# A change to a kernel

A Trainium2 kernel in raw Bass. Each change is traced through the code before it is run; then its result is given, and at the end why.

## The inputs

The reference program's inputs, by name, type and shape:

~~~text
x: float32 [8, 256, 64, 64]
L0_conv_w_qkv: float32 [768, 256, 1, 1]
L0_conv_w_dw: float32 [768, 1, 5, 5]
L0_conv_w_pw: float32 [768, 8, 1, 1]
L0_conv_w_proj: float32 [256, 512, 1, 1]
L0_conv_bn_gamma: float32 [256]
L0_conv_bn_beta: float32 [256]
L0_conv_bn_mean: float32 [256]
L0_conv_bn_var: float32 [256]
L0_ffn_gate_w: float32 [256, 8]
L0_ffn_gate_b: float32 [8]
L0_ffn_w1: float32 [8, 256, 1024]
L0_ffn_b1: float32 [8, 1024]
L0_ffn_w2: float32 [8, 1024, 256]
L0_ffn_b2: float32 [8, 256]
~~~

## The kernel

This version passes the check below. Parts that the changes do not touch are left out, as marked.

~~~python
import concourse.bass as bass
from concourse import mybir
from contextlib import ExitStack
B, CH, HW = 8, 256, 64
NTOK = HW * HW
KC = CH // 128
TILE = 512
NT = NTOK // TILE
BLK = 4
POS = BLK * BLK
NB = HW // BLK
GRID = NB + 1
GG = GRID * GRID
NGRID = POS * GG
NTRT = -(-NGRID // 128)
NTR = -(-NTRT // 4)
NCHUNK = 6
NG = 16
CHUNKS = [("k", 0), ("v", 0), ("k", 1), ("v", 1), ("q", 0), ("q", 1)]
FIRST_Q = 4
NPAIR = NG // 2
AHEAD = 4
HALVES = ((0, 0), (0, 1), (1, 0))
NE, CAP, FF = 8, 5120, 1024
FT = FF // 128
NSLOT = NE * CAP
TOKENS = B * NTOK
QUADS = TOKENS // TILE
NSB = CAP // TILE
# ... lines 30 to 36 stand in the diff
class Ring:
    def __init__(self, size, keys):
        self.size, self.at = size, {k: (n % size, n // size) for n, k in enumerate(keys)}
        assert len(keys) % size == 0
        self.per = len(keys) // size
    def __getitem__(self, key):
        return self.at[key]
def nothing(*_):
    pass
def hold(eng, sem, value):
    eng.wait_ge(sem, value)
    eng.nop(nofuse=True)
# ... lines 49 to 105 left out
def psum_rings():
    main, turn = [], []
    layer_norm(dict(mu=lambda u: main.append(("mu", u)), norm=lambda u: main.append(("norm", u)),
                    var=nothing, root=nothing, recip=nothing))
    image(dict(ln=nothing, recip=nothing, prep=nothing, out=nothing, vka=nothing,
               qkv=lambda t: main.extend(("qkv", t, w) for w in range(NT)),
               tr=lambda t: turn.extend(("tr", t, m) for m in range(NTR)),
# ... lines 113 to 124 stand in the diff
    ALU, ACT, AX = mybir.AluOpType, mybir.ActivationFunctionType, mybir.AxisListType
    G, T = psum_rings()
    with ExitStack() as ctx:
        def sb(name, shape, dt=f32):
            return ctx.enter_context(nc.sbuf_tensor(name, shape, dt))
        def under(*specs):
            with ExitStack() as shared:
                return [shared.enter_context(nc.sbuf_tensor(*spec)) for spec in specs]
        def sem(name):
            return ctx.enter_context(nc.semaphore(name))
        xt = [sb(f"xt{i}", [128, KC, TILE]) for i in range(2)]
        xn = sb("xn", [128, KC, NTOK])
# ... lines 137 to 161 stand in the diff
        bnr = sb("bnr", [128, 4, CH])
        gate = sb("gate", [128, KC, NE])
        gate_b = sb("gate_b", [128, NE])
        carry = sb("carry", [128, NE])
        small = sb("small", [128, 2, 4, 24])
        stat = sb("stat", [128, 2, 4, 16])
        sidx = sb("sidx", [128, 4, 4], u32)
        con = sb("con", [128, NCON])
# ... lines 170 to 175 stand in the diff
        std = [kt[0:8, i * 256:(i + 1) * 256] for i in range(2)]
# ... lines 177 to 182 stand in the diff
        sq = [cif[:, 2048 + i * 1024:3072 + i * 1024].rearrange("p (k n) -> p k n", k=KC) for i in range(2)]
# ... lines 184 to 190 stand in the diff
        Kb = ctx.enter_context(nc.psum_tensor("K0", [128, 512], f32))
        Sb = [Kb, Vb[0]]
        g_full = [sem(f"g_full{i}") for i in range(3)]
        g_out = [sem(f"g_out{i}") for i in range(3)]
        t_full = [sem(f"t_full{i}") for i in range(2)]
        t_out = [sem(f"t_out{i}") for i in range(2)]
# ... lines 197 to 202 stand in the diff
        begin_at_1 = [*g_out, *t_out, *v_out]
        prime = sb("prime", [128, 10, NE])
        xt_in = [sem(f"xt_in{i}") for i in range(2)]
        sq_done = sem("sq_done")
        ss_done, root_done, inv_done = sem("ss_done"), sem("root_done"), sem("inv_done")
        ci_in = [sem(f"ci_in{g}") for g in range(NG)]
        dwt_in = [sem(f"dwt_in{i}") for i in range(2)]
        toep_done = sem("toep_done")
        toep_high, toep_split = sem("toep_high"), sem("toep_split")
# ... lines 212 to 223 left out
        def full(eng, b, key):
            bank, n = G[key]
            eng.wait_ge(g_full[bank], b * G.per + n + 1)
            return Gb[bank], g_out[bank]
        def tfull(eng, b, key):
            bank, n = T[key]
            eng.wait_ge(t_full[bank], b * T.per + n + 1)
            return Tb[bank], t_out[bank]
        def emptied(eng, b, key):
            bank, n = G[key]
            hold(eng, g_out[bank], b * G.per + n + 2)
# ... lines 235 to 240 stand in the diff
            return xn[:, :, :].rearrange("p k (s n) -> p k s n", s=POS)[:, :, :, 32 * u:32 * u + 32]
        def grid_view(w):
            qy, pair = w // 2, w % 2
# ... lines 244 to 247 left out
        @block.sync
        def _(sp):
            loads = [(con[:, :], D["con"]), (wq[:, :, :, :], D["wq"]), (wp[:, :, :], D["wp"]), (pwt[:, :, :, :], D["pw"]),
# ... lines 251 to 257 stand in the diff
            for i, first in enumerate([*qe_out, *y1_out]):
                sp.dma_start(prime[:, i, :], D["gate_b"].to_broadcast([128, NE])).then_inc(first, 16)
            with sp.Fori(0, B) as b:
# ... lines 261 to 268 left out
                def load_dwt(t_):
                    if t_ < 2:
                        hold(sp, toep_done, b * 96 + 1)
# ... lines 272 to 291 stand in the diff
                                     qe[:, g % 4, :]).then_inc(qe_out[g % 4], 16)
                load_x(("ln", 0))
                load_x(("ln", 1))
                load_dwt(0)
# ... lines 296 to 314 stand in the diff
                    emptied(sp, b, ("proj", u, 0))
                    emptied(sp, b, ("proj", u, 1))
                    sp.dma_start(D["y1"][bass.ds(b * NTOK + u * TILE, TILE), :].rearrange("(j p) d -> p j d", p=128),
# ... lines 318 to 323 left out
        def _(pool):
            for first in [*begin_at_1, k_out, toep_done, carried]:
                pool.sem_inc(first, 1)
            for i, first in enumerate(sc_out):
# ... lines 328 to 334 stand in the diff
            nc.gpsimd.memset(eps[:, 0:1], 1e-6).then_inc(setup, 1)
            nc.gpsimd.memset(eps[:, 1:2], 1e-5).then_inc(setup, 1)
            nc.gpsimd.memset(eps[:, 2:3], 1e-15).then_inc(setup, 1)
            hold(pool, w_in, W_IN)
            hold(pool, zfill, 16 * (NSLOT // 512))
# ... lines 340 to 350 stand in the diff
                for u in range(NT):
                    hold(pool, sidx_done, b * 8 + u + 1)
                    for j in range(4):
                        nc.gpsimd.indirect_dma_start(
                            out=D["slots"], out_offset=bass.IndirectOffsetOnAxis(ap=sidx[:, u % 4, j:j + 1], axis=0),
                            in_=tn[u % 4][:, j, :], in_offset=None,
                            bounds_check=NSLOT - 1, oob_is_err=False).then_inc(sc_out[u % 4], 16)
# ... lines 358 to 360 left out
        def _(pe):
            def bank(b, key):
                i, n = G[key]
                pe.wait_ge(g_out[i], b * G.per + n + 1)
                return Gb[i], g_full[i]
            def tbank(b, key):
                i, n = T[key]
                pe.wait_ge(t_out[i], b * T.per + n + 1)
                return Tb[i], t_full[i]
            mm = nc.tensor.matmul
            pe.sem_inc(conv_done, 16)
            pe.wait_ge(w_in, W_IN)
            pe.wait_ge(setup, 8 + 4)
            with pe.Fori(0, B) as b:
                def mu(u):
# ... lines 376 to 378 left out
                    for k in range(KC):
                        last = mm(o[:, :], mean_w[:, :], xt[s][:, k, :], start=k == 0, stop=k == 1)
                    last.then_inc(done, 1)
                def var(u):
# ... lines 383 to 385 left out
                    for h in range(2):
                        at = 7 - (2 * (u % 4) + h)
                        for k in range(KC):
                            last = mm(Sb[u // 4][0:8, 0:256], c_["row7"][:, at:at + 8], sq[u % 2][:, k, 256 * h:256 * h + 256],
                                      start=u % 4 + h + k == 0, stop=u % 4 + h + k == 5)
                    last.then_inc(ss_done, 1)
                def norm(u):
# ... lines 393 to 395 left out
                    for h in range(2):
                        r = 2 * (u % 4) + h
                        last = mm(o[:, 256 * h:256 * h + 256], ident[0:8, r:r + 1].to_broadcast([8, 128]), std[u // 4],
# ... lines 399 to 404 left out
                def qkv(t_):
# ... lines 406 to 408 left out
                    for w in range(NT):
                        o, done = bank(b, ("qkv", t_, w))
                        for k in range(KC):
                            last = mm(o[:, :], wq[:, k, t_, :], xn[:, k, w * TILE:(w + 1) * TILE],
                                      start=k == 0, stop=k == 1)
                        last.then_inc(done, 1)
                def tr(t_):
                    kind, h = CHUNKS[t_]
                    grid_ready(pe, b, t_)
                    def own_vk(m4):
                        i, n = T[("tr", t_, m4)]
                        pe.wait_ge(t_out[i], b * T.per + n + 2)
                        for j, m, n_ in tiles_of(m4):
                            last = mm(Kb[:, 0:129], ktn[0:n_, m, :], vt[0:n_, m4 % 2, j, :], start=m == 0, stop=m == NTRT - 1)
                        if m4 == NTR - 1:
                            last.then_inc(k_full, 1)
# ... lines 425 to 427 left out
                    for m4 in range(NTR):
                        o, done = tbank(b, ("tr", t_, m4))
                        for j, m, n_ in tiles_of(m4):
                            last = nc.tensor.transpose(o[0:n_, 128 * j:128 * j + 128], flat[:, 128 * m:128 * m + n_], ident)
                        last.then_inc(done, 1)
# ... lines 433 to 436 left out
                def conv(t_, half):
                    for g in range(8 * half, 8 * half + 8):
                        n = NG * t_ + g
                        i = (n // 2) % 2
                        if g % 2 == 0:
                            pe.wait_ge(in_split, b * 48 + n // 2 + 1)
                            pe.wait_ge(toep_split, b * 48 + n // 2 + 1)
                            pe.wait_ge(v_out[i], b * 24 + n // 4 + 1)
                        o = Vb[i]
                        at = 256 * (g % 2)
# ... lines 447 to 455 stand in the diff
                            turn_conv(t_, g // 2 - 1)
                def turn_conv(t_, p):
                    n = NG * t_ + 2 * p
                    pe.wait_ge(v_out[(n // 2) % 2], b * 24 + n // 4 + 2)
                    o, done = tbank(b, ("ct", t_, p))
                    for i in range(4):
                        last = nc.tensor.transpose(o[:, 128 * i:128 * i + 128],
                                                   qe[:, (2 * p + i // 2) % 4, 128 * (i % 2):128 * (i % 2) + 128], ident)
                    last.then_inc(done, 1)
                def vka(h):
                    pe.wait_ge(k_out, b * 4 + 2 * h + 2)
                    for p in (6, 7):
                        i, n = T[("ct", 2 * h + 1, p)]
                        pe.wait_ge(t_out[i], b * T.per + n + 2)
                    for m in range(32):
                        hf, s = m // POS, m % POS
                        last = mm(Kb[:, 0:129], kta[:, hf, s, :], vta[:, hf, s, :], start=m == 0, stop=m == 31)
                    last.then_inc(k_full, 1)
                def out():
                    for i in range(4):
                        pe.wait_ge(qe_out[i], b * 128 + 128 + 16)
                    pe.wait_ge(k_out, b * 4 + 5)
# ... lines 478 to 487 stand in the diff
                        mm(o[:, :], vk[:, c, :], tile_of(c, s), start=True, stop=True).then_inc(done, 1)
                        if c == 0:
# ... lines 490 to 495 stand in the diff
                    pe.wait_ge(xt_in[sl], (b * XT.per + n) * 16 + 16)
                    for i in range(2):
                        o, done = bank(b, ("proj", s, i))
                        for j in range(2):
                            at = (2 * i + j) * 128
# ... lines 501 to 503 left out
                            for k in range(KC):
                                last = mm(oo[:, 128 * k:128 * k + 128], xt[sl][:, k, at:at + 128], ident,
                                          start=False, stop=k == 1)
                        last.then_inc(done, 1)
                def turn(s):
                    pe.wait_ge(tn_done, b * NT + s + 1)
                    for k in range(KC):
                        o, done = tbank(b, ("tn", s, k))
# ... lines 512 to 537 stand in the diff
        def pairs_ahead(t_, p):
            n = NPAIR * t_ + p
            last = NPAIR * (FIRST_Q if t_ < FIRST_Q else NCHUNK)
            return [n + 1] if n + 1 < last else [], [n + AHEAD] if n + AHEAD < last else []
        def conv_evacuation(eng, b, t_, half, mine, relu, copy, split):
            kind, h = CHUNKS[t_]
            for p in range(4 * half, 4 * half + 4):
# ... lines 545 to 552 left out
                eng.wait_ge(conv_done, b * 96 + n + 2 + 16)
                if kind != "q" and p >= 2:
                    j, m = T[("ct", t_, p - 2)]
                    eng.wait_ge(t_full[j], b * T.per + m + 1)
                elif kind != "q" and t_ > 0 or t_ == 4 and p < 2:
                    j, m = T[("ct", t_ - 1, 6 + p)]
                    eng.wait_ge(t_full[j], b * T.per + m + 1)
# ... lines 560 to 578 left out
        def _(act):
            A = nc.scalar.activation
            act.wait_ge(zset, 1)
            for i in range(NSLOT * CH // (128 * 1024)):
                act.dma_start(D["slots"][i * 512:(i + 1) * 512, :].rearrange("(p r) d -> p (r d)", p=128),
                              zero).then_inc(zfill, 16)
            act.wait_ge(setup, 8)
            act.wait_ge(bn_eps, 1)
            A(bnr[:, 3, :], bnr[:, 3, :], ACT.Sqrt, bias=eps[:, 1:2]).then_inc(bn_sd, 1)
            with act.Fori(0, B) as b:
                def relu(dst, src, done):
                    A(dst, src, ACT.Relu).then_inc(done, 1)
# ... lines 591 to 594 left out
                def mu(u):
# ... lines 596 to 598 left out
                    A(sq[u % 2].rearrange("p k (s n) -> p k s n", s=POS), block_rows(u), ACT.Square).then_inc(sq_done, 1)
                def root(half):
                    act.wait_ge(ss_done, b * NT + 4 * half + 4)
                    A(std[half], Sb[half][0:8, 0:256], ACT.Sqrt, bias=eps[0:8, 0:1]).then_inc(root_done, 1)
                def ln():
                    layer_norm(dict(mu=mu, var=nothing, root=root, recip=nothing, norm=nothing))
                def qkv(t_):
                    kind, h = CHUNKS[t_]
                    for w in range(0, NT, 2):
# ... lines 608 to 623 stand in the diff
                            act.wait_ge(ci_in[g + i], b * 96 + 16 * (t_ + 1))
                        A(conv_hi[t_ >= FIRST_Q][:, g:g + 2, :, :], conv_in[:, g:g + 2, :, :].bitcast(f32), ACT.Copy)\
                            .then_inc(in_high, 1)
# ... lines 627 to 632 stand in the diff
                        o, done = tfull(act, b, ("tr", t_, m4))
                        o = o[:, :].rearrange("p (j c) -> p j c", j=4)
                        n, rows = len(tiles_of(m4)), tiles_of(m4)[-1][2]
                        if CHUNKS[t_][0] == "k":
                            relu(ktn[0:rows, 4 * m4:4 * m4 + n, :], o[0:rows, 0:n, :], done)
# ... lines 638 to 647 stand in the diff
                            emptied(act, b, ("inv", s, c - 2))
                        elif s:
                            emptied(act, b, ("inv", s - 1, c + 2))
                        o, done = full(act, b, ("num", s, c))
                        A(num[c % 2], o[:, :], ACT.Copy).then_inc(done, 1)
                def proj(s):
                    act.wait_ge(var_done, b * NT + s + 1)
                    A(stat[:, s % 2, :, 8:9], stat[:, s % 2, :, 7:8], ACT.Sqrt, bias=eps[:, 1:2]).then_inc(sd_done, 1)
                def turn(s):
                    for k in range(KC):
                        o, done = tfull(act, b, ("tn", s, k))
                        A(tnt[:, k, :], o[:, :], ACT.Copy).then_inc(done, 1)
                image(dict(ln=ln, qkv=qkv, tr=tr, prep=prep, out=nothing, vka=nothing, den=dens, attend=attend, proj=proj,
                           turn=turn, logit=nothing, recip=nothing, rank=nothing, flush=lambda t_: turned(act, b, t_, 7, 0, copy),
                           conv=lambda t_, half: conv_evacuation(act, b, t_, half, 0, relu, copy, split)))
        @block.vector
        def _(dve):
# ... lines 665 to 671 left out
            dve.wait_ge(setup, 8)
# ... lines 673 to 675 left out
            link0(V.tensor_tensor(bnr[:, 0, :], bnr[:, 0, :], bnr[:, 3, :], ALU.mult))
            link0(V.tensor_tensor(bnr[:, 2, :], bnr[:, 2, :], bnr[:, 0, :], ALU.mult))
# ... lines 678 to 684 stand in the diff
                def link(ins):
                    here[0] += 1
# ... lines 687 to 694 left out
                def mu(u):
                    s, n = XT[("ln", u)]
                    dve.wait_ge(xt_in[s], (b * XT.per + n) * 16 + 16)
# ... lines 698 to 705 left out
                def inverse(half):
                    dve.wait_ge(root_done, b * 2 + half + 1)
                    V.reciprocal(std[half], std[half]).then_inc(inv_done, 1)
                def norm(u):
                    o, done = full(dve, b, ("norm", u))
                    V.tensor_tensor(block_rows(u), block_rows(u), o[:, :].rearrange("p (o s n) -> p o s n", o=1, s=POS)
                                    .to_broadcast([128, KC, POS, 2 * NB]), ALU.mult).then_inc(done, 1)
                def ln():
                    layer_norm(dict(mu=mu, var=nothing, root=nothing, recip=inverse, norm=norm))
                def qkv(t_):
                    kind, h = CHUNKS[t_]
                    for w in range(1, NT, 2):
# ... lines 718 to 725 stand in the diff
                    h, conv = c % 2, c // 2
                    dve.wait_ge(k_full, b * 4 + 2 * h + conv + 1)
# ... lines 728 to 739 stand in the diff
                        V.tensor_tensor(conv_in[:, g:g + 2, :, :], conv_in[:, g:g + 2, :, :].bitcast(f32),
                                        conv_hi[t_ >= FIRST_Q][:, g:g + 2, :, :], ALU.subtract).then_inc(in_split, 1)
                def prep(t_):
                    split([NPAIR * t_], range(NPAIR * t_, NPAIR * t_ + AHEAD))
                def tr(t_):
# ... lines 745 to 751 left out
                            copy(vt[0:rows, m4 % 2, 0:n, 0:128], o[0:rows, 0:n, :], done)
                    if CHUNKS[t_][0] == "v":
# ... lines 754 to 760 stand in the diff
                def attend(s):
                    for c in range(4):
                        o, done = full(dve, b, ("inv", s, c))
# ... lines 764 to 770 left out
                def proj(s):
                    dve.wait_ge(y1_out[s % 2], (b * 4 + s // 2) * 16 + 16)
                    for i in range(2):
                        o, done = full(dve, b, ("proj", s, i))
                        V.tensor_tensor(y1[s % 2][:, 2 * i:2 * i + 2, :], o[:, :].rearrange("p (j d) -> p j d", j=2),
                                        bias[:, :].rearrange("p (o d) -> p o d", o=1).to_broadcast([128, 2, CH]),
                                        ALU.add).then_inc(done, 1)
# ... lines 778 to 790 left out
                    for j in range(4):
                        ins = V.tensor_scalar(tn[s % 4][:, j, :], y1[s % 2][:, j, :], st[:, j, 6:7], st[:, j, 14:15],
# ... lines 793 to 806 stand in the diff
                    link(V.tensor_tensor(cand, cand, over4(c_["rev"]), ALU.mult))
                    link(V.tensor_reduce(st[:, :, 10:11], cand, AX.X, ALU.max))
# ... lines 809 to 818 stand in the diff
                                         carry[:, :].rearrange("p (o e) -> p o e", o=1).to_broadcast([128, 4, NE]), ALU.add))
                    V.tensor_tensor(carry[:, :], carry[:, :], o[:, 32:32 + NE], ALU.add).then_inc(carried, 1)
                    link(V.tensor_tensor(pos, pos, oh, ALU.mult))
# ... lines 822 to 830 left out
                    V.tensor_tensor(sidx[:, s % 4, :].rearrange("p (j o) -> p j o", o=1), st[:, :, 11:12], st[:, :, 13:14],
                                    ALU.add).then_inc(sidx_done, 1)
# ... lines 833 to 836 left out
def experts(nc, D):
# ... lines 838 to 841 left out
    with ExitStack() as ctx:
        def sb(name, shape, dt=f32):
            return ctx.enter_context(nc.sbuf_tensor(name, shape, dt))
        def sem(name):
            return ctx.enter_context(nc.semaphore(name))
# ... lines 847 to 857 left out
        ident = sb("ident2", [128, 128])
        prime = sb("prime2", [128, 2, NE])
        Rb = [ctx.enter_context(nc.psum_tensor(f"R{i}", [128, 512], f32)) for i in range(2)]
        Hb = [ctx.enter_context(nc.psum_tensor(f"H{i}", [128, 512], f32)) for i in range(4)]
        Yb = [ctx.enter_context(nc.psum_tensor(f"Y{i}", [128, 512], f32)) for i in range(2)]
# ... lines 863 to 915 left out
        def _(pe):
            mm = nc.tensor.matmul
            pe.wait_ge(id_in, 16)
            with pe.Fori(0, NE // 2) as ep:
                def turn(m):
                    pe.wait_ge(rows_in[m % 2], (ep * NSB + m // 2 + 1) * 16)
                    for k in range(KC):
                        pe.wait_ge(r_out[k], ep * PER + m + 1)
                        for j in range(4):
                            last = nc.tensor.transpose(Rb[k][:, 128 * j:128 * j + 128], rows[m % 2][:, j, 128 * k:128 * k + 128],
                                                       ident[:, :])
                        last.then_inc(r_full[k], 1)
                def first(m):
# ... lines 929 to 933 left out
                    for f in range(FT):
                        pe.wait_ge(h_out[f % 4], 2 * (ep * PER + m) + f // 4 + 1)
                        for k in range(KC):
                            for hw, hx in HALVES:
                                last = mm(Hb[f % 4][:, :], w1[par][hw][:, k, 128 * f:128 * f + 128], rowt[s][hx][:, k, :],
# ... lines 939 to 984 left out
                def split(par, layer):
                    src, dst = ((w1s, w1[par]), (w2s, w2[par]))[layer]
                    dve.wait_ge(w_in[layer], (ep * 4 + 2 * par + 2) * 16)
                    V.tensor_copy(dst[0][:, :, :], src[:, :, :]).then_inc(w_hi, 1)
                    dve.wait_ge(w_hi, ep * 4 + 2 * par + layer + 1)
                    V.tensor_tensor(dst[1][:, :, :], src[:, :, :], dst[0][:, :, :], ALU.subtract).then_inc(w_split, 1)
# ... lines 991 to 1019 left out
def combine(nc, keep, D, out):
# ... lines 1021 to 1023 left out
    with ExitStack() as ctx:
        def sb(name, shape, dt=f32):
            return ctx.enter_context(nc.sbuf_tensor(name, shape, dt))
        def sem(name):
            return ctx.enter_context(nc.semaphore(name))
# ... lines 1029 to 1039 left out
        ident = sb("ident3", [128, 128])
        prime = sb("prime3", [128, 2, NE])
        Pb = [ctx.enter_context(nc.psum_tensor(f"P{i}", [128, 512], f32)) for i in range(4)]
# ... lines 1043 to 1091 left out
        def _(pe):
            pe.wait_ge(id_in, 16)
            with pe.Fori(0, B) as b:
                for u in range(NT):
                    pe.wait_ge(z_done, b * NT + u + 1 + NS)
                    for k in range(KC):
                        i = 2 * (u % 2) + k
                        pe.wait_ge(p_out[i], b * 4 + u // 2 + 1)
                        for j in range(4):
                            last = nc.tensor.transpose(Pb[i][:, 128 * j:128 * j + 128], v[u % 2][:, j, 128 * k:128 * k + 128],
# ... lines 1102 to 1104 left out
        def _(act):
            A = nc.scalar.activation
# ... lines 1107 to 1126 left out
        def _(dve):
# ... lines 1128 to 1134 left out
            with dve.Fori(0, B) as b:
# ... lines 1136 to 1140 left out
                for u in range(NT + 1):
                    if u < NT:
# ... lines 1143 to 1152 left out
                        V.tensor_tensor(vv, ll, yy, ALU.add).then_inc(z_done, 1)
# ... lines 1154 to 1163 left out
def metaformer(nc, D, out):
    f32, u32 = mybir.dt.float32, mybir.dt.uint32
    D["slots"] = nc.dram_tensor("slots", (NSLOT, CH), f32, kind="Internal").ap()
    D["ybuf"] = nc.dram_tensor("ybuf", (NSLOT, CH), f32, kind="Internal").ap()
    D["y1"] = nc.dram_tensor("y1", (TOKENS, CH), f32, kind="Internal").ap()
    with ExitStack() as ctx:
        keep = (ctx.enter_context(nc.sbuf_tensor("dlog", [128, TOKENS // 128, NE], f32)),
                ctx.enter_context(nc.sbuf_tensor("kept", [128, TOKENS // 128], f32)),
                ctx.enter_context(nc.sbuf_tensor("gidx", [128, TOKENS // 128], u32)))
# ... lines 1173 to 1175 left out
def constants():
    import numpy as np
    con = np.zeros((128, NCON), np.float32)
# ... lines 1179 to 1196 stand in the diff
    wq = np.asarray(w_qkv).reshape(768, CH)[ch]
    wq = wq.transpose(2, 0, 1).reshape(KC, 128, NCHUNK, 128).transpose(1, 0, 2, 3)
    wp = np.asarray(w_proj).reshape(CH, 512).T.reshape(4, 128, CH).transpose(1, 0, 2)
    pad = np.zeros((768, 11, 11), np.float32)
    pad[:, 3:8, 3:8] = np.asarray(w_dw).reshape(768, 5, 5)
    py, qa, qq = np.arange(4), np.arange(2), np.arange(4)
# ... lines 1203 to 1211 left out
def kernel(**inputs):
# ... lines 1213 to 1216 left out
    arrays = lay_out(i["x"], i["L0_conv_w_qkv"], i["L0_conv_w_dw"], i["L0_conv_w_pw"], i["L0_conv_w_proj"],
                     i["L0_ffn_gate_w"], i["L0_ffn_b1"])
    for name in ("bn_gamma", "bn_beta", "bn_mean", "bn_var"):
# ... lines 1220 to 1226 stand in the diff
    out = nc.dram_tensor("out", (B, CH, NTOK), mybir.dt.float32, kind="ExternalOutput").ap()
    metaformer(nc, D, out)
    r = run_bass_kernel_spmd(nc, [arrays], core_ids=[0])
    return np.asarray(r.results[0]["out"]).reshape(B, CH, HW, HW)
~~~

## The check

Each version is built for the chip and then run in the instruction-level simulator with its race detector on. The run must end, and the outputs must be finite and agree with the reference within bounds. A version can fail by a data race, a semaphore race, a deadlock, NaN or inf, wrong values, a read of memory that it has not written, or a refusal by the build. The simulator fills memory that was never written with NaN and refuses most reads of bytes that still belong to an earlier tile.

## Change 1, to the kernel above

~~~diff
--- before.py
+++ after.py
@@ -30,7 +30,7 @@
 FMAX = 3.4028234663852886e38
 CON = {}
 _at = 0
-for _name, _n in (("ident", 128), ("gmask", 128), ("tri", 128), ("gm16", 16), ("carry0", NE), ("rev", NE), ("row7", 15)):
+for _name, _n in (("ident", 128), ("gmask", 128), ("gm16", 16), ("carry0", NE), ("rev", NE), ("row7", 15)):
     CON[_name] = (_at, _at + _n)
     _at += _n
 NCON = _at
@@ -113,12 +113,11 @@
                conv=lambda t, half: turn.extend(("ct", t, p - 1) for p in range(4 * half, 4 * half + 4)
                                                 if p and CHUNKS[t][0] != "q"),
                flush=lambda t: turn.append(("ct", t, 7)),
-               den=lambda s: main.append(("den", s)),
+               den=nothing,
                attend=lambda s: main.extend((k, s, c) for c in range(4) for k in ("num", "inv")),
                proj=lambda s: main.extend(("proj", s, i) for i in range(2)),
                turn=lambda s: turn.extend(("tn", s, k) for k in range(2)),
-               logit=lambda s: main.append(("logit", s)),
-               rank=lambda s: main.append(("rank", s))))
+               logit=nothing, rank=lambda s: turn.append(("rank", s))))
     return Ring(3, main), Ring(2, turn)
 def mixer_and_dispatch(nc, keep, D):
     f32, f32r, u32 = mybir.dt.float32, mybir.dt.float32r, mybir.dt.uint32
@@ -137,25 +136,26 @@
         grid = sb("grid", [128, BLK, BLK, GRID, GRID])
         [conv_in] = under(("conv_in", [128, NG, GRID, GRID], f32r))
         late = sb("late", [128, NG * GG])
-        [toep_lo] = under(("toep_lo", [128, 4, 4, 128], f32r))
-        toep = sb("toep", [128, 4, 4, 128])
+        [toep_lo] = under(("toep_lo", [128, 2, 2, 4, 128], f32r))
+        toep = sb("toep", [128, 2, 2, 4, 128])
         dwt = sb("dwt", [128, 2, NG, 64])
         pwt = sb("pwt", [128, NCHUNK, NG, 8])
         [conv_hi_b] = under(("conv_hi_b", [128, NG, GRID, GRID], f32r))
         kt = sb("kt", [128, NTRT * 128])
-        [toep_hi_b] = under(("toep_hi_b", [128, 4, 4, 128], f32r))
+        toep_hi_b, toep_lo_b = under(("toep_hi_b", [128, 2, 2, 4, 128], f32r), ("toep_lo_b", [128, 2, 4, 128], f32r))
         kta = sb("kta", [128, 2, POS, 128])
         vt = sb("vt", [128, 2, 4, 129])
         [rec] = under(("rec", [128, 2, TILE], f32r))
         qe = sb("qe", [128, 4, 256])
-        conv_hi_a, toep_hi_a = under(("conv_hi_a", [128, NG, GRID, GRID], f32r), ("toep_hi_a", [128, 4, 4, 128], f32r))
+        conv_hi_a, toep_hi_a, toep_lo_a = under(("conv_hi_a", [128, NG, GRID, GRID], f32r),
+                                                ("toep_hi_a", [128, 2, 2, 4, 128], f32r), ("toep_lo_a", [128, 2, 4, 128], f32r))
         q0 = sb("q0", [128, 2, NTOK])
         wq = sb("wq", [128, KC, NCHUNK, 128])
         wp = sb("wp", [128, 4, CH])
         vk = sb("vk", [128, 4, 128])
         dn = sb("dn", [128, 4, 64])
-        spread = sb("spread", [128, 4, 128], f32r)
-        ones = sb("ones", [128, 128])
+        zeros_and_ones = sb("zeros_and_ones", [128, 6, 128], f32r)
+        chosen = sb("chosen", [128, 2, 5, NE], f32r)
         mean_w = sb("mean_w", [128, 128])
         eps = sb("eps", [128, 3])
         bias = sb("bias", [128, CH])
@@ -170,6 +170,8 @@
         dlog, kept, gidx = keep
         c_ = {k: con[:, a:b] for k, (a, b) in CON.items()}
         ident = c_["ident"]
+        spread = zeros_and_ones[:, 0:4, :]
+        tri, ones = zeros_and_ones[:, 4, :], zeros_and_ones[:, 5, :]
         ktn = kt[:, :].rearrange("p (m c) -> p m c", m=NTRT)
         vta = kt[:, 0:32 * 129].rearrange("p (h s c) -> p h s c", h=2, s=POS)
         ktf = kta[:, :, :, :].rearrange("p h s c -> p (h s c)")
@@ -177,6 +179,8 @@
         den = [kt[0:64, i * 512:(i + 1) * 512] for i in range(2)]
         tnt = kt[:, 1024:2048].rearrange("p (k n) -> p k n", k=KC)
         conv_hi, toep_hi = [conv_hi_a, conv_hi_b], [toep_hi_a, toep_hi_b]
+        toep_third = [a[:, at:at + 1024].rearrange("p (g q m) -> p g q m", g=2, q=4)
+                      for a, at in ((q0[:, :, :].rearrange("p h n -> p (h n)"), NG * GG + 2048), (ktf, 2048))]
         cif = late[:, :]
         y1 = [cif[:, i * 1024:(i + 1) * 1024].rearrange("p (j d) -> p j d", j=4) for i in range(2)]
         ao = [a.rearrange("p (c n) -> p c n", c=4) for a in (cif[:, 2048:4096], kt[:, 2048:4096])]
@@ -184,7 +188,7 @@
         num = [cif[:, 4096:4608], kt[:, 4096:4608]]
         tn = [ktf[:, i * 1024:(i + 1) * 1024].rearrange("p (j d) -> p j d", j=4) for i in range(4)]
         qr = [q0[:, 0, :], xn[:, 0, :], q0[:, 1, :], xn[:, 1, :]]
-        zero = q0[:, 1, NTOK - 1024:NTOK]
+        zero = q0[:, 0, 0:1024]
         Gb = [ctx.enter_context(nc.psum_tensor(f"G{i}", [128, 512], f32)) for i in range(3)]
         Vb = [ctx.enter_context(nc.psum_tensor(f"V{i}", [128, 512], f32)) for i in range(2)]
         Tb = [ctx.enter_context(nc.psum_tensor(f"T{i}", [128, 512], f32)) for i in range(2)]
@@ -197,6 +201,8 @@
         v_out = [sem(f"v_out{i}") for i in range(2)]
         conv_done = sem("conv_done")
         k_full, k_out = sem("k_full"), sem("k_out")
+        den_full, den_out = sem("den_full"), sem("den_out")
+        logit_full, logit_out = sem("logit_full"), sem("logit_out")
         w_in = sem("w_in")
         setup = sem("setup")
         zset, zfill = sem("zset"), sem("zfill")
@@ -235,6 +241,11 @@
         def grid_ready(eng, b, t_):
             for w in (NT - 3, NT - 2, NT - 1):
                 emptied(eng, b, ("qkv", t_, w))
+        def matrices(n):
+            late_ = n >= NPAIR * FIRST_Q
+            made = toep[:, n % 3, :, :, :] if n % 3 < 2 else toep_third[late_]
+            low = toep_lo[:, n % 3, :, :, :] if n % 3 < 2 else (toep_lo_a, toep_lo_b)[late_][:, :, :, :]
+            return made, toep_hi[late_][:, n % 2, :, :, :], low
         def tiles_of(m4):
             return [(j, 4 * m4 + j, min(128, NGRID - 128 * (4 * m4 + j))) for j in range(4) if 4 * m4 + j < NTRT]
         def block_rows(u):
@@ -251,7 +262,7 @@
                      (gate[:, :, :], D["gate_w"]), (gate_b[:, :], D["gate_b"].to_broadcast([128, NE]))]
             loads += [(bnr[:, i, :], D[k].to_broadcast([128, CH])) for i, k in
                       enumerate(("bn_gamma", "bn_beta", "bn_mean", "bn_var"))]
-            loads += [(kt[:, 0:4 * 128], D["spread"])]
+            loads += [(kt[:, 0:6 * 128], D["zeros_and_ones"])]
             for dst, src in loads:
                 sp.dma_start(dst, src).then_inc(w_in, 16)
             assert 16 * len(loads) == W_IN
@@ -272,20 +283,20 @@
                     else:
                         hold(sp, toep_done, b * 96 + 16 * (t_ - 1) + 1)
                     sp.dma_start(dwt[:, t_ % 2, :, :], D["dw"][t_, :, :, :]).then_inc(dwt_in[t_ % 2], 16)
-                def regroup(t_, half):
-                    if half == 0:
+                def regroup(t_, p):
+                    if p == 0:
                         grid_ready(sp, b, t_)
                         if t_ == 0:
                             for i in range(2):
                                 hold(sp, y1_out[i], b * 64 + 16)
-                    for g in range(8 * half, 8 * half + 8):
+                    for g in (2 * p, 2 * p + 1):
                         hold(sp, conv_done, b * 96 + 16 * t_ + g + 1)
                         sp.dma_start(conv_in[:, g, :, :].rearrange("p i j -> p (i j)").bitcast(f32),
                                      grid[8 * g:8 * g + 8, :, :, :, :].rearrange("p y x i j -> p (y x) (i j)"))\
                             .then_inc(ci_in[g], 16)
-                def q_back(t_, half):
+                def q_back(t_, p):
                     h = CHUNKS[t_][1]
-                    for g in range(8 * half, 8 * half + 8):
+                    for g in (2 * p, 2 * p + 1):
                         n = NG * t_ + g
                         hold(sp, v_out[(n // 2) % 2], b * 24 + n // 4 + 2)
                         sp.dma_start(qr[2 + h][8 * g:8 * g + 8, :].rearrange("p (s n) -> p s n", s=POS),
@@ -296,19 +307,23 @@
                 load_dwt(1)
                 for u in range(2, NT):
                     load_x(("ln", u))
-                regroup(0, 0)
-                regroup(0, 1)
+                for p in range(NPAIR):
+                    regroup(0, p)
                 for t_ in range(1, NCHUNK):
-                    if CHUNKS[t_ - 1][0] == "q":
-                        q_back(t_ - 1, 0)
-                    regroup(t_, 0)
-                    if CHUNKS[t_ - 1][0] == "q":
-                        q_back(t_ - 1, 1)
-                    regroup(t_, 1)
+                    sends_q = CHUNKS[t_ - 1][0] == "q"
+                    if sends_q:
+                        for p in range(NPAIR // 2):
+                            q_back(t_ - 1, p)
+                    for p in range(NPAIR // 2):
+                        regroup(t_, p)
+                    for p in range(NPAIR // 2, NPAIR):
+                        regroup(t_, p)
+                        if sends_q:
+                            q_back(t_ - 1, p)
                     if t_ + 1 < NCHUNK:
                         load_dwt(t_ + 1)
-                q_back(5, 0)
-                q_back(5, 1)
+                for p in range(NPAIR):
+                    q_back(NCHUNK - 1, p)
                 load_x(("proj", 0))
                 load_x(("proj", 1))
                 for u in range(NT):
@@ -328,7 +343,7 @@
                 pool.dma_start(prime[:, 6 + i, :], D["gate_b"].to_broadcast([128, NE])).then_inc(first, 16)
             nc.gpsimd.memset(zero, 0.0).then_inc(zset, 1)
             nc.gpsimd.memset(grid[:, :, :, :, :], 0.0).then_inc(setup, 1)
-            nc.gpsimd.memset(ones[:, :], 1.0).then_inc(setup, 1)
+            nc.gpsimd.memset(chosen[:, :, :, :].bitcast(f32), 0.0).then_inc(setup, 1)
             nc.gpsimd.memset(mean_w[:, :], 1.0 / CH).then_inc(setup, 1)
             nc.gpsimd.memset(dn[:, :, :], 0.0).then_inc(setup, 1)
             nc.gpsimd.memset(vt[:, :, :, 128:129], 1.0).then_inc(setup, 1)
@@ -340,11 +355,13 @@
             with pool.Fori(0, B) as b:
                 for t_ in range(NCHUNK):
                     hold(pool, dwt_in[t_ % 2], b * 48 + 16 * (t_ // 2) + 16)
+                    if t_ == FIRST_Q:
+                        hold(pool, k_full, b * 4 + 4)
                     for g in range(NG):
                         n = NG * t_ + g
-                        hold(pool, conv_done, b * 96 + n + 13)
+                        hold(pool, conv_done, b * 96 + n + 11)
                         nc.gpsimd.tensor_tensor(
-                            toep[:, n % 4, :, :].rearrange("p q (c s) -> p q c s", c=8),
+                            matrices(n // 2)[0][:, n % 2, :, :].rearrange("p q (c s) -> p q c s", c=8),
                             dwt[:, t_ % 2, g, :].rearrange("p (q o s) -> p q o s", q=4, o=1).to_broadcast([128, 4, 8, POS]),
                             pwt[:, t_, g, :].rearrange("p (o c s) -> p o c s", o=1, s=1).to_broadcast([128, 4, 8, POS]),
                             ALU.mult).then_inc(toep_done, 1)
@@ -447,9 +464,9 @@
                         for q in range(4):
                             y, x = q // 2, q % 2
                             for hw, hx in HALVES:
-                                w = (toep_hi[t_ >= FIRST_Q], toep_lo)[hw]
+                                w = matrices(n // 2)[1 + hw]
                                 v = (conv_hi[t_ >= FIRST_Q], conv_in)[hx]
-                                last = mm(o[:, at:at + 256], w[:, n % 4, q, :], v[:, g, y:y + NB, x:x + NB],
+                                last = mm(o[:, at:at + 256], w[:, n % 2, q, :], v[:, g, y:y + NB, x:x + NB],
                                           start=q + hw + hx == 0, stop=q + hw == 4)
                         last.then_inc(conv_done, 1)
                         if g % 2 and g > 1 and CHUNKS[t_][0] != "q":
@@ -478,10 +495,11 @@
                 def tile_of(c, s):
                     return qr[c].rearrange("p (s n) -> p s n", s=POS)[:, :, 32 * s:32 * s + 32]
                 def dens(s):
-                    o, done = bank(b, ("den", s))
+                    if s >= 2:
+                        pe.wait_ge(den_out, b * NT + s - 1)
                     for c in range(4):
-                        last = mm(o[0:64, :], dn[:, c, :], tile_of(c, s), start=c == 0, stop=c == 3)
-                    last.then_inc(done, 1)
+                        last = mm(Vb[s % 2][0:64, :], dn[:, c, :], tile_of(c, s), start=c == 0, stop=c == 3)
+                    last.then_inc(den_full, 1)
                 def attend(s):
                     for c in range(4):
                         o, done = bank(b, ("num", s, c))
@@ -490,6 +508,8 @@
                             pe.wait_ge(rec_done, b * NT + s + 1)
                         o, done = bank(b, ("inv", s, c))
                         mm(o[:, :], spread[:, c, :], rec[:, s % 2, :], start=True, stop=True).then_inc(done, 1)
+                        if s >= 2 and c:
+                            logits_of(s - 2, [c - 1] if c < 3 else [2, 3])
                 def proj(s):
                     emptied(pe, b, ("inv", s, 3))
                     sl, n = XT[("proj", s)]
@@ -512,26 +532,29 @@
                         for j in range(4):
                             last = nc.tensor.transpose(o[:, 128 * j:128 * j + 128], tn[s % 4][:, j, 128 * k:128 * k + 128], ident)
                         last.then_inc(done, 1)
+                def logits_of(s, js):
+                    if js[0] == 0:
+                        for k in range(KC):
+                            i, n = T[("tn", s, k)]
+                            pe.wait_ge(t_out[i], b * T.per + n + 2)
+                        if s:
+                            pe.wait_ge(logit_out, b * NT + s)
+                    for j in js:
+                        for k in range(KC):
+                            last = mm(Kb[:, NE * j:NE * j + NE], tnt[:, k, 128 * j:128 * j + 128], gate[:, k, :],
+                                      start=k == 0, stop=k == 1)
+                    if js[-1] == 3:
+                        last.then_inc(logit_full, 1)
                 def logit(s):
-                    o, done = bank(b, ("logit", s))
-                    for k in range(KC):
-                        i, n = T[("tn", s, k)]
-                        pe.wait_ge(t_out[i], b * T.per + n + 2)
-                    for j in range(4):
-                        for k in range(KC):
-                            last = mm(o[:, NE * j:NE * j + NE], tnt[:, k, 128 * j:128 * j + 128], gate[:, k, :],
-                                      start=k == 0, stop=k == 1)
-                    last.then_inc(done, 1)
+                    if s + 2 >= NT:
+                        logits_of(s, range(4))
                 def rank(s):
                     pe.wait_ge(oh_done, b * NT + s + 1)
-                    oh = small[:, s % 2, :, 0:NE]
-                    o, done = bank(b, ("rank", s))
-                    mm(o[:, 0:32], c_["tri"], oh, start=True, stop=False)
-                    for j in range(3):
-                        for jj in range(j + 1, 4):
-                            mm(o[:, NE * jj:NE * jj + NE], ones[:, :], oh[:, j, :], start=False, stop=(j == 2))
+                    o, done = tbank(b, ("rank", s))
+                    mm(o[:, 0:5 * NE], tri, chosen[:, s % 2, :, :], start=True, stop=False)
                     for j in range(4):
-                        last = mm(o[:, 32:32 + NE], ones[:, :], oh[:, j, :], start=j == 0, stop=j == 3)
+                        last = mm(o[:, NE * (j + 1):5 * NE], ones, chosen[:, s % 2, j:j + 1, :].to_broadcast([128, 4 - j, NE]),
+                                  start=False, stop=j == 3)
                     last.then_inc(done, 1)
                 image(dict(ln=ln, qkv=qkv, tr=tr, prep=nothing, conv=conv, flush=lambda t_: turn_conv(t_, 7), vka=vka, out=out,
                            den=dens, recip=nothing, attend=attend, proj=proj, turn=turn, logit=logit, rank=rank))
@@ -608,16 +631,13 @@
                         o, done = full(act, b, ("qkv", t_, w))
                         ins = A(grid_view(w), o[:, :].rearrange("p (x i j) -> p x i j", x=2, i=NB), ACT.Copy)
                         if kind == "q":
-                            if t_ == 4 and w == 0:
-                                act.wait_ge(zfill, 16 * (NSLOT // 512))
                             ins = A(qr[h][:, w * TILE:(w + 1) * TILE], o[:, :], ACT.Relu)
                         ins.then_inc(done, 1)
-                def split(matrices, inputs):
-                    for n in matrices:
+                def split(pairs, inputs):
+                    for n in pairs:
                         act.wait_ge(toep_done, b * 96 + 2 * n + 3)
-                        at = 2 * (n % 2)
-                        A(toep_hi[n >= NPAIR * FIRST_Q][:, at:at + 2, :, :], toep[:, at:at + 2, :, :], ACT.Copy)\
-                            .then_inc(toep_high, 1)
+                        made, high, low = matrices(n)
+                        A(high, made, ACT.Copy).then_inc(toep_high, 1)
                     for n in inputs:
                         g, t_ = 2 * (n % NPAIR), n // NPAIR
                         for i in range(2):
@@ -627,6 +647,8 @@
                 def prep(t_):
                     if t_ == FIRST_Q:
                         act.wait_ge(k_full, b * 4 + 4)
+                    else:
+                        act.wait_ge(zfill, 16 * (NSLOT // 512))
                     split([NPAIR * t_], range(NPAIR * t_, NPAIR * t_ + AHEAD))
                 def tr(t_):
                     for m4 in range(0, NTR, 2):
@@ -638,10 +660,10 @@
                         else:
                             copy(vt[0:rows, m4 % 2, 0:n, 0:128], o[0:rows, 0:n, :], done)
                 def dens(s):
-                    o, done = full(act, b, ("den", s))
+                    act.wait_ge(den_full, b * NT + s + 1)
                     if s >= 2:
                         full(act, b, ("inv", s - 2, 3))
-                    A(den[s % 2], o[0:64, :], ACT.Identity, bias=eps[0:64, 2:3]).then_inc(done, 1)
+                    A(den[s % 2], Vb[s % 2][0:64, :], ACT.Identity, bias=eps[0:64, 2:3]).then_inc(den_out, 1)
                 def attend(s):
                     for c in range(4):
                         if c >= 2:
@@ -678,7 +700,7 @@
             V.tensor_tensor(bias[:, :], bnr[:, 1, :], bnr[:, 2, :], ALU.subtract).then_inc(setup, 1)
             V.tensor_tensor(wp[:, :, :], wp[:, :, :], bnr[:, 0:1, :].to_broadcast([128, 4, CH]), ALU.mult).then_inc(setup, 1)
             V.tensor_copy(carry[:, :], c_["carry0"]).then_inc(setup, 1)
-            V.tensor_copy(spread[:, :, :], kt[:, 0:4 * 128].rearrange("p (c m) -> p c m", c=4)).then_inc(setup, 1)
+            V.tensor_copy(zeros_and_ones[:, :, :], kt[:, 0:6 * 128].rearrange("p (c m) -> p c m", c=6)).then_inc(setup, 1)
             dve.wait_ge(setup, 12)
             with dve.Fori(0, B) as b:
                 here = [0]
@@ -718,8 +740,6 @@
                         o, done = full(dve, b, ("qkv", t_, w))
                         ins = V.tensor_copy(grid_view(w), o[:, :].rearrange("p (x i j) -> p x i j", x=2, i=NB))
                         if kind == "q":
-                            if t_ == 4 and w == 1:
-                                dve.wait_ge(zfill, 16 * (NSLOT // 512))
                             ins = V.tensor_scalar_max(qr[h][:, w * TILE:(w + 1) * TILE], o[:, :], 0.0)
                         ins.then_inc(done, 1)
                 def kv(c):
@@ -728,12 +748,11 @@
                     V.tensor_tensor(vk[:, c, :], Kb[:, 0:128], c_["gmask"], ALU.mult)
                     V.tensor_scalar(dn[:, c, 16 * c:16 * c + 16], c_["gm16"], Kb[:, 128:129], None, ALU.mult)\
                         .then_inc(k_out, 1)
-                def split(matrices, inputs):
-                    for n in matrices:
+                def split(pairs, inputs):
+                    for n in pairs:
                         dve.wait_ge(toep_high, b * 48 + n + 1)
-                        at = 2 * (n % 2)
-                        V.tensor_tensor(toep_lo[:, at:at + 2, :, :], toep[:, at:at + 2, :, :],
-                                        toep_hi[n >= NPAIR * FIRST_Q][:, at:at + 2, :, :], ALU.subtract).then_inc(toep_split, 1)
+                        made, high, low = matrices(n)
+                        V.tensor_tensor(low, made, high, ALU.subtract).then_inc(toep_split, 1)
                     for n in inputs:
                         g, t_ = 2 * (n % NPAIR), n // NPAIR
                         dve.wait_ge(in_high, b * 48 + n + 1)
@@ -754,7 +773,7 @@
                         kv(CHUNKS[t_][1])
                         V.memset(vta[:, :, :, 128:129], 1.0)
                 def recip(s):
-                    emptied(dve, b, ("den", s))
+                    dve.wait_ge(den_out, b * NT + s + 1)
                     link(V.reciprocal(den[s % 2], den[s % 2]))
                     link(V.tensor_copy(rec[0:64, s % 2, :], den[s % 2]))
                     V.tensor_tensor(rec[64:128, s % 2, :], den[s % 2], rec[0:64, s % 2, :], ALU.subtract).then_inc(rec_done, 1)
@@ -793,14 +812,14 @@
                                               ALU.subtract, ALU.mult)
                     ins.then_inc(tn_done, 1)
                 def logit(s):
-                    o, done = full(dve, b, ("logit", s))
+                    dve.wait_ge(logit_full, b * NT + s + 1)
                     st, sm = stat[:, s % 2, :, :], small[:, s % 2, :, :]
-                    oh, lg, cand = sm[:, :, 0:8], sm[:, :, 8:16], sm[:, :, 16:24]
+                    oh, lg, cand = chosen[:, s % 2, 0:4, :], sm[:, :, 8:16], sm[:, :, 16:24]
                     d = dlog[:, bass.ds(b * 32 + 4 * s, 4), :]
                     over4 = lambda a: a.rearrange("p (o e) -> p o e", o=1).to_broadcast([128, 4, NE])
-                    V.tensor_tensor(lg, o[:, 0:32].rearrange("p (j e) -> p j e", j=4), over4(gate_b[:, :]),
-                                    ALU.add).then_inc(done, 1)
-                    emptied(dve, b, ("logit", s))
+                    V.tensor_tensor(lg, Kb[:, 0:32].rearrange("p (j e) -> p j e", j=4), over4(gate_b[:, :]),
+                                    ALU.add).then_inc(logit_out, 1)
+                    dve.wait_ge(logit_out, b * NT + s + 1)
                     link(V.tensor_reduce(st[:, :, 9:10], lg, AX.X, ALU.max))
                     link(V.tensor_tensor(d, lg, st[:, :, 9:10].to_broadcast([128, 4, NE]), ALU.subtract))
                     link(V.tensor_scalar(cand, d, 0.0, None, ALU.is_ge))
@@ -809,10 +828,10 @@
                     V.tensor_tensor(oh, over4(c_["rev"]), st[:, :, 10:11].to_broadcast([128, 4, NE]),
                                     ALU.is_equal).then_inc(oh_done, 1)
                 def rank(s):
-                    o, done = full(dve, b, ("rank", s))
+                    o, done = tfull(dve, b, ("rank", s))
                     dve.wait_ge(oh_done, b * NT + s + 1)
                     st, sm = stat[:, s % 2, :, :], small[:, s % 2, :, :]
-                    oh, pos = sm[:, :, 0:8], sm[:, :, 16:24]
+                    oh, pos = chosen[:, s % 2, 0:4, :], sm[:, :, 16:24]
                     at = bass.ds(b * 32 + 4 * s, 4)
                     dve.wait_ge(carried, b * NT + s + 1)
                     link(V.tensor_tensor(pos, o[:, 0:32].rearrange("p (j e) -> p j e", j=4),
@@ -1179,18 +1198,19 @@
     p = np.arange(128)
     con[:, slice(*CON["ident"])] = np.eye(128)
     con[:, slice(*CON["gmask"])] = p[:, None] // 8 == p[None, :] // 8
-    con[:, slice(*CON["tri"])] = p[:, None] <= p[None, :]
     con[:, slice(*CON["gm16"])] = p[:, None] // 8 == np.arange(16)[None, :]
     con[:, slice(*CON["carry0"])] = np.arange(NE)[None, :] * CAP - 1
     con[:, CON["row7"][0] + 7] = 1.0 / CH
     con[:, slice(*CON["rev"])] = NE - np.arange(NE)[None, :]
     return con
-def spread_rows():
+def zeros_and_ones():
     import numpy as np
-    p, w = np.arange(128), np.zeros((64, 4, 128), np.float32)
+    p, w = np.arange(128), np.zeros((128, 6, 128), np.float32)
     for c in range(4):
-        w[16 * c + p // 8, c, p] = 1.0
-    return np.concatenate([w, w]).reshape(128, 512)
+        w[16 * c + p // 8, c, p] = w[64 + 16 * c + p // 8, c, p] = 1.0
+    w[:, 4] = p[:, None] <= p[None, :]
+    w[:, 5] = 1.0
+    return w.reshape(128, 6 * 128)
 def lay_out(x, w_qkv, w_dw, w_pw, w_proj, gate_w, b1):
     import numpy as np
     ch = np.array([[24 * (16 * h + g) + 8 * "qkv".index(kind) + c for g in range(NG) for c in range(8)] for kind, h in CHUNKS])
@@ -1220,7 +1240,7 @@
         arrays[name] = np.asarray(i["L0_conv_" + name]).reshape(1, CH)
     arrays["gate_b"] = np.asarray(i["L0_ffn_gate_b"]).reshape(1, NE)
     arrays["w1"], arrays["w2"], arrays["b2"] = (np.asarray(i["L0_ffn_" + n]) for n in ("w1", "w2", "b2"))
-    arrays["con"], arrays["spread"] = constants(), spread_rows()
+    arrays["con"], arrays["zeros_and_ones"] = constants(), zeros_and_ones()
     arrays = {"in_" + k: np.ascontiguousarray(v) for k, v in arrays.items()}
     nc = bacc.Bacc("TRN2", target_bir_lowering=False, num_devices=1)
     D = {k[3:]: nc.dram_tensor(k, v.shape, mybir.dt.from_np(v.dtype), kind="ExternalInput").ap() for k, v in arrays.items()}
~~~

### Trace

1. Hunks, in order.
 - `CON` loses `tri`. The `den` and `logit` entries leave the main ring, and `rank` moves to the T ring.
 - `toep` and `toep_lo` become pair-shaped. `toep_lo_a`, `toep_lo_b`, `zeros_and_ones` and `chosen` are added, and `ones` becomes a view.
 - `toep_third` lies over q0 and `ktf`, and `zero` moves to `q0[:, 0, 0:1024]`.
 - `den_full/out` and `logit_full/out` are new. `matrices(n)` picks made, high and low slots.
 - The startup load covers 768 columns of `kt`. SP's regroup and q_back now go by pair.
 - Pool clears `chosen`, holds on `k_full`, and its hold drops from `n + 13` to `n + 11`.
 - PE: conv operands come from `matrices`, den goes to `Vb`, logits go to `Kb` inside `attend`, and rank uses f32r.
 - ACT and DVE: the zfill waits move to `prep`, and the split, den, logit and rank partners follow. Host constants are rebuilt.

2. Ring sizes. Main is mu 8, norm 8, qkv 48, num/inv 64, proj 16, which gives 144, or 48 per bank. T gains 8 ranks, so its parity holds. `assert len(keys) % size == 0` holds.

3. What does `under` do? It closes its stack on return, so its tensors lie under the next allocation: `toep_lo` lies on `toep`, `toep_hi_b` plus `toep_lo_b` lie on `kta`, and `conv_hi_a`, `toep_hi_a`, `toep_lo_a` lie on q0. `toep_lo_b` starts at element 2048 of `kta`, and `toep_third[1]` is `ktf` at 2048. `toep_lo_a` starts at 16*289+2048 = 6672, the same as `toep_third[0]`. It ends at 7696, inside 8192. Made and low are therefore the same bytes, and the subtraction is in place at identical addresses.

4. Made/low ring of three pairs. Pool writes matrix n after `conv_done >= b*96 + n + 11`. Conv m completes at `b*96 + 16 + m + 1`, so the wait covers m = n-6. For n=6 that is conv 0, and for n=7 it is conv 1: pair 3 replaces pair 0. For n=40 it is conv 34, and for n=95 it is conv 89. PE has read the low matrix and DVE has read made. 48 % 3 = 0 carries the ring over the batch edge. This ring closes on `n + 11`.

5. High ring of two pairs. ACT writes pair m to `n % 2`, so conv m-2 must be over. The old pool hold, `n + 13`, gave this through `toep_done`; the new one gives only conv m-3. Does another wait supply it? `conv_evacuation` has `eng.wait_ge(conv_done, b * 96 + n + 2 + 16)`, and `pairs_ahead` asks for n+1. If ACT meets that wait for every p, splitting pair n+1 comes after conv n-1, which is enough. If lines 545 to 552 skip half of the p's for each engine before the wait, an even p has only conv n-2 behind it from that wait. Those lines are left out, so this is neither shown as a fault nor closed by a printed line. The printed wait stands at loop level.

6. Can Pool write q0's third slot while attention still reads `qr[2]` of the earlier batch? Pair 2's conv hold passes early. Pool's own loop ends each batch with `hold(pool, sidx_done, b * 8 + u + 1)` through u=7. That follows rank 7 on PE, after every `tile_of` read. Closed. On the late side, pair 32 has 32 % 3 = 2 and goes to `ktf`; `hold(pool, k_full, b * 4 + 4)` puts it after `vka(1)` read `kta`. Earlier q0 thirds finish with conv pair 29, and q_back of chunk 4 comes after that.

7. Zero source. Slot-clearing DMAs read `q0[:, 0, 0:1024]`. `conv_hi_a` overwrites it only in ACT's split, after `prep`'s new `act.wait_ge(zfill, ...)`. Pool holds zfill before its loop. The matrices in q0 start at 4624. DVE's q write at chunk 4 follows the convolutions of earlier chunks, hence zfill. Closed.

8. SP order. For chunk 5: q_back 0-3, regroup 0-3, then regroup 4, q_back 4, and so on. Conv pair 4 needs the evacuation of pair 2. Evacuation 4 reuses the `qe` slots of pair 0, already sent. Regroup 7 needs conv 7, thus evacuation 5, whose slots were sent by q_back 3. There is no cycle. q_back(5) runs alone.

9. Den in `Vb[s % 2]`. `out()` waits on all `qe_out`, so the last q evacuations are finished. For s=2 the wait is `den_out >= b*8 + 1`, meaning den 0 was read; s=7 asks for 6, den 5. Next-batch use of Vb follows `rec_done` for s=7, which DVE raises after `den_out`. DVE's reciprocal waits `b*NT + s + 1`. The counts fit, and TensorE write against ScalarE read is ordered.

10. Logits in `Kb`. `out()` waits `k_out >= b*4 + 5`, freeing the bank. For s=1, `logit_out >= b*8 + 1` covers logit 0. The groups j run one after another, so each `start` clears bits only of finished groups. Attend 2 to 7 issue logits 0 to 5 with js [0], [1], [2,3], and the tail covers 6 and 7: eight increments. DVE must call logit(s-2) after attend(s), and turn must precede it; the order inside `image` is left out. The tail guard `s + 2 >= NT` fits that order.

11. Rank. The first matmul writes 40 columns with `start=True`: tri times five blocks, block 4 being zero. Then ones times chosen j goes to blocks j+1..4, widths 32, 24, 16, 8. Column block 4 sums all four, and each earlier block gets its predecessors. This equals the old result, with 0/1 values exact in f32r. The bits are set over all 40 columns by the first matmul, so the later ones add. DVE reads 0:32 and 32:40. The T bank is released by `done`.

12. `chosen` block 4 is written by `memset(...bitcast(f32))`, and blocks 0-3 by DVE as f32r. PE waits `setup, 8 + 4`, and the count is unchanged because this memset replaces the `ones` one. Whether the builder wants f32r producers here the Trainium skill does not say. Reuse of `chosen[s % 2]` follows rank(s-2) on DVE if the image keeps that order.

13. `zeros_and_ones`: the host gives 128 x 768, and `kt` has 4736 columns. The DVE copy has matching shapes, and load counts stay the same. SBUF growth is 768-640-128+80 floats, 320 bytes.

14. Weighing. No printed line yields a certain failure. The riskiest access is ACT's write of the two-pair high ring; the printed `conv_done` wait at loop level closes it if every p reaches it. Otherwise a data race with PE comes first. The f32 memset under f32r is the lesser risk. The forecast is a pass, with real doubt on the high ring.

Verdict before the run: it passes the check (chance of passing: 60 in 100).

### Result

The version failed with a data race.

~~~text
RaceCondition: Single-core race (core 0)
WRITE(toep_hi_b) without proper synchronization with prior op READ(toep_hi_b) which is PE instruction #1352, but this WRITE is only synchronized with PE instructions through #1350.
Prior Instruction I-3526 :  PE Matmult out=[dt.float32@V1_set:[[512, 128], [1, 256]]] in=[dt.float32r@conv_in_set+578:[[4624, 128], [17, 16], [1, 16]], dt.float32r@toep_hi_b_set+1024:[[2048, 128], [1, 128]]] start_tensor_calc=False stop_tensor_calc=False tile_size=(128, 128) tile_position=(0, 0) 
Current Instruction I-5379 : ACT Activation wait:S[toep_done]>=R[Activation_tmp_5376] out=[dt.float32r@toep_hi_b_set+1024:[[2048, 128], [1, 1024]]] in=[dt.float32@kta_set+2048:[[4096, 128], [1, 1024]], 0, 1, 0] func=ActivationFunctionType.Copy  update:S[toep_high]++1
~~~

## Trying a fix

Step 5 found this. ACT reads `kta_set+2048`, the made slot of pair 35, and writes `toep_hi_b_set+1024`, where PE #1352 reads pair 33; #1350 likely ends pair 32. A repair must restore `2 * n + 14`, once given by `n + 13`, while keeping `n + 11`.

~~~diff
--- before.py
+++ after.py
@@ -637,4 +637,5 @@
                     for n in pairs:
                         act.wait_ge(toep_done, b * 96 + 2 * n + 3)
+                        act.wait_ge(conv_done, b * 96 + 2 * n + 14)
                         made, high, low = matrices(n)
                         A(high, made, ACT.Copy).then_inc(toep_high, 1)
~~~

For pair 35 the wait asks `b * 96 + 84`, which is 16 at the start plus the 68 convolutions through pair 33. ACT formerly waited for this same count through Pool, so the wait should close no new cycle. DVE's read of the old high slot precedes that convolution through `toep_split`. The main doubt is a second fault behind the first, in the bank moves or the order inside `image`. Chance of passing: 78 in 100.

The patched version passed the check.

The run confirms that the added wait removes the race and closes no cycle; the patched version was not run on a chip. It cures the fault and keeps Pool's longer lead. It gives up the overlap of ACT's high copy with the convolutions of pair n-2, which was the fault. That `#1350` ends pair 32 stays a likely reading. The printed code shows no other place that needs this mend.

## Why change 1 failed

The rule is slot reuse, and it comes from the code: a high copy has two slots (`n % 2`), so pair n may be written only after the convolutions of pair n-2. Before the change Pool's `n + 13` protected these slots through `toep_done`. The matrix that ACT waits for could not be made earlier. The Trainium skill's overview says that engines run in parallel and synchronise only through semaphores, so a chip could load overwritten weights.

The trace in hindsight. Step 5 left the question open, and step 14 weighed it the wrong way. Step 5 found the exact place, with "the new one gives only conv m-3", and noted that an even p would have only conv n-2 behind it from that wait. It left open whether ACT meets `eng.wait_ge(conv_done, b * 96 + n + 2 + 16)` for every p, and step 14 forecast a pass on that unproved condition.

The printed signature `conv_evacuation(eng, b, t_, half, mine, relu, copy, split)` and ACT's call with `half, 0, relu` point to evacuation shared between two engines. That ACT has then waited for pair 32 but not for pair 33 before it splits pair 35 is likely, and the message agrees with it. Lines 545 to 552, which would settle it, are left out.

The printed `("ct", t_, p - 2)` wait is no substitute. It stands after the `conv_done` wait of the same p, which already covers pair p, and the conditions `kind != "q"` and `t_ == 4 and p < 2` leave p = 2 of chunk 4 without any such wait. With the lost two counts, the weight belonged on a data race.

Step 8 has a slip: `qe` has four slots and a pair takes two of them (`g % 4`), so evacuation 4 replaces pair 2, not pair 0. `q_back` 2 is issued before regroup 4, so its conclusion of no cycle stands. Step 1 says that the `zfill` waits move to `prep`; only ACT's does, while DVE's is dropped and, as step 7 says, is covered by the order of the convolutions. The counts of steps 4, 9, 10 and 13 hold on a recheck.

To carry over. When a producer's hold is relaxed because its own ring grew, recount every smaller ring that was protected only through that hold. Here the two-slot high copies relied on Pool's `n + 13`, and a wait that may belong to only one engine's turns should not be credited for every pair.
